# A change to a kernel

A Trainium2 kernel in Tile. Each change is traced through the code before it is run; then its result is given, and at the end why.

## The inputs

From the reference program:

~~~python
kernel_name = 'mk_sandwich_d1_jaxref_r4_da72ca'
_drawn_inputs = setup_inputs
def setup_inputs(seed: int=0):
    np.random.seed(seed)
    _w = jnp.asarray
    def _L0_attn_setup():
        import jax, jax.numpy as jnp
        import numpy as np
        DIM = 256
        DIM_HEAD = 64
        HEADS = DIM // DIM_HEAD
        B, N = (2, 512)
        LN_EPS = 1e-05
        RMS_EPS = 1e-08
        def _rmsnorm(x, gamma):
            d = x.shape[-1]
            norm = jnp.linalg.norm(x, axis=-1, keepdims=True) * d ** (-0.5)
            return x / jnp.maximum(norm, RMS_EPS) * gamma
        def _layernorm(x, gamma, beta):
            mu = jnp.mean(x, axis=-1, keepdims=True)
            var = jnp.var(x, axis=-1, keepdims=True)
            return (x - mu) * jax.lax.rsqrt(var + LN_EPS) * gamma + beta
        key = jax.random.key(seed)
        ks = jax.random.split(key, 8)
        s = DIM ** (-0.5)
        return {'x': jax.random.normal(ks[0], (B, N, DIM), dtype=jnp.float32), 'ln_gamma': jnp.ones((DIM,), jnp.float32), 'ln_beta': jnp.zeros((DIM,), jnp.float32), 'q_gamma': jnp.ones((DIM_HEAD,), jnp.float32), 'k_gamma': jnp.ones((DIM_HEAD,), jnp.float32), 'w_q': jax.random.normal(ks[1], (DIM, DIM), jnp.float32) * s, 'w_k': jax.random.normal(ks[2], (DIM, DIM), jnp.float32) * s, 'w_v': jax.random.normal(ks[3], (DIM, DIM), jnp.float32) * s, 'w_o': jax.random.normal(ks[4], (DIM, DIM), jnp.float32) * s, 'b_o': jnp.zeros((DIM,), jnp.float32)}
    _L0_attn_in = _L0_attn_setup()
    def _L0_ffn_setup():
        import jax, jax.numpy as jnp
        import numpy as np
        B, S, H, E = (2, 2048, 256, 8)
        SCALE = 0.5
        key = jax.random.key(seed)
        k1, k2 = jax.random.split(key)
        x = jax.random.normal(k1, (B, S, H), dtype=jnp.float32)
        gate_w = jax.random.normal(k2, (E, H), dtype=jnp.float32) * 0.02
        coeff = SCALE * (1.0 + 0.05 * jnp.arange(E, dtype=jnp.float32))
        expert_w = coeff[:, None, None] * jnp.eye(H, dtype=jnp.float32)
        return {'x': x, 'gate_w': gate_w, 'expert_w': expert_w}
    _L0_ffn_in = _L0_ffn_setup()
    _d = {'L0_attn_x': _L0_attn_in['x'], 'L0_attn_ln_gamma': _L0_attn_in['ln_gamma'], 'L0_attn_ln_beta': _L0_attn_in['ln_beta'], 'L0_attn_q_gamma': _L0_attn_in['q_gamma'], 'L0_attn_k_gamma': _L0_attn_in['k_gamma'], 'L0_attn_w_q': _L0_attn_in['w_q'], 'L0_attn_w_k': _L0_attn_in['w_k'], 'L0_attn_w_v': _L0_attn_in['w_v'], 'L0_attn_w_o': _L0_attn_in['w_o'], 'L0_attn_b_o': _L0_attn_in['b_o'], 'L0_ffn_gate_w': _L0_ffn_in['gate_w'], 'L0_ffn_expert_w': _L0_ffn_in['expert_w']}
    _x0 = _d['L0_attn_x']
    _d['L0_attn_x'] = jax.random.normal(jax.random.fold_in(jax.random.key(seed), 1), (2, 2048, 256), dtype=_x0.dtype)
    del _x0
    return _d
def setup_inputs(seed=0):
    import zlib
    import numpy as np
    out = dict(_drawn_inputs(seed))
    spreads = {'L0_attn_ln_gamma': (1.0, 0.2),
     'L0_attn_ln_beta': (0.0, 0.1),
     'L0_attn_q_gamma': (1.0, 0.2),
     'L0_attn_k_gamma': (1.0, 0.2),
     'L0_attn_b_o': (0.0, 0.1)}
    factors = {}
    for name, (base, spread) in spreads.items():
        noise = np.random.default_rng([zlib.crc32(name.encode()), seed]).standard_normal(out[name].shape)
        drawn = base * np.exp(spread * noise) if base else spread * noise
        out[name] = jnp.asarray(drawn.astype(out[name].dtype))
    for name, factor in factors.items():
        out[name] = (out[name] * factor).astype(out[name].dtype)
    return out
~~~

## The kernel

This version passes the check below. Parts that the changes do not touch are left out, as marked.

~~~python
from contextlib import ExitStack
import concourse.bass as bass
import concourse.tile as tile
from concourse import mybir
from concourse.masks import make_identity, make_upper_triangular
from concourse._compat import with_exitstack
F32 = mybir.dt.float32
I32 = mybir.dt.int32
U32 = mybir.dt.uint32
AF = mybir.ActivationFunctionType
ALU = mybir.AluOpType
AX = mybir.AxisListType
LN_EPS = 1e-5
RMS_EPS = 1e-8
GAMMA_MAX = 5.0
@with_exitstack
def kernel_body(
    ctx: ExitStack,
    tc: tile.TileContext,
    x: bass.AP,
    ln_gamma: bass.AP,
    ln_beta: bass.AP,
# ... lines 23 to 32 left out
):
    nc = tc.nc
    P = 128
    B, N, D = x.shape
    E = gate_w.shape[0]
    DH = q_gamma.shape[0]
    H = D // DH
    NCH = D // P
    NT = N // P
    NTT = B * NT
    KB = 512
    NKB = N // KB
    QT4 = KB // P
    XG = 4
    HP = P // DH
    const = ctx.enter_context(tc.tile_pool(name="const", bufs=1))
    store = ctx.enter_context(tc.tile_pool(name="store", bufs=1))
# ... lines 50 to 52 left out
    def load_x(g, pool, tag="xg", bufs=2):
        xs[g] = pool.tile([P, XG, D], F32, tag=tag, name=f"x{g}", bufs=bufs)
        nc.sync.dma_start(
            out=xs[g],
            in_=x_f[g * XG * P : (g + 1) * XG * P, :].rearrange("(c p) d -> p c d", p=P),
        )
    def x_tile(t):
        return xs[t // XG][:, t % XG, :]
    gq_all = const.tile([P, DH], F32, tag="gq_all", name="gq_all")
    gk_all = const.tile([P, DH], F32, tag="gk_all", name="gk_all")
# ... lines 63 to 65 left out
    def load_raw(raw, src, name):
        w = raw.tile([P, NCH, D], F32, tag="wraw", name=name)
        nc.scalar.dma_start(out=w, in_=src.rearrange("(c p) i -> p c i", p=P))
        return w
    ident = const.tile([P, P], F32, tag="ident", name="ident")
    make_identity(nc, ident)
    eps = const.tile([P, 1], F32, tag="eps", name="eps")
    nc.gpsimd.memset(eps, LN_EPS)
    mhalf = const.tile([P, 2 * H], F32, tag="mhalf", name="mhalf")
    nc.gpsimd.memset(mhalf, -0.5)
    ones = const.tile([P, 1], F32, tag="ones", name="ones")
    nc.gpsimd.memset(ones, 1.0)
    eidx = const.tile([P, E], F32, tag="eidx", name="eidx")
    for e in range(E):
        nc.gpsimd.memset(eidx[:, e : e + 1], float(e - E))
    g_ln = const.tile([P, NCH], F32, tag="g_ln", name="g_ln")
    b_ln = const.tile([P, NCH], F32, tag="b_ln", name="b_ln")
    nc.gpsimd.dma_start(out=g_ln, in_=ln_gamma.rearrange("(c p) -> p c", p=P))
    nc.gpsimd.dma_start(out=b_ln, in_=ln_beta.rearrange("(c p) -> p c", p=P))
    g_q = const.tile([P, 1], F32, tag="g_q", name="g_q")
    g_k = const.tile([P, 1], F32, tag="g_k", name="g_k")
# ... lines 87 to 89 left out
    bo = const.tile([P, D], F32, tag="bo", name="bo")
    nc.gpsimd.dma_start(out=bo, in_=b_o.partition_broadcast(P))
    gate_raw = const.tile([E, D], F32, tag="gate_raw", name="gate_raw")
    nc.gpsimd.dma_start(out=gate_raw, in_=gate_w)
    gqk = const.tile([P, DH], F32, tag="gqk", name="gqk")
    nc.vector.tensor_tensor(gqk, gq_all, gk_all, ALU.mult)
    gqk2 = const.tile([P, DH], F32, tag="gqk2", name="gqk2")
    nc.vector.tensor_tensor(gqk2, gqk, gqk, ALU.mult)
    gmx2 = const.tile([P, 1], F32, tag="gmx2", name="gmx2")
    nc.vector.tensor_reduce(gmx2, gqk2, AX.X, ALU.max)
    bounded = const.tile([P, 1], I32, tag="bounded", name="bounded")
    nc.vector.tensor_scalar(bounded, gmx2, GAMMA_MAX**2, None, ALU.is_le)
    bound = const.tile([P, 1], F32, tag="bound", name="bound")
    nc.scalar.activation(bound, gmx2, AF.Sqrt, scale=float(DH))
    nbound = const.tile([P, 1], F32, tag="nbound", name="nbound")
    nc.vector.tensor_scalar(nbound, bound, -1.0, None, ALU.mult)
    wqkT = const.tile([P, NCH, 2, D], F32, tag="wqkT", name="wqkT")
    wvT = const.tile([P, NCH, D], F32, tag="wvT", name="wvT")
    woT = const.tile([P, NCH, D], F32, tag="woT", name="woT")
    gateT = const.tile([P, NCH, E], F32, tag="gateT", name="gateT")
    with ExitStack() as s:
        raw = s.enter_context(tc.tile_pool(name="raw_w", bufs=3))
        psum_w = s.enter_context(tc.tile_pool(name="psum_w", bufs=4, space=bass.MemoryType.PSUM))
        def turn_weight(w, dst, name):
            pt = psum_w.tile([P, KB // P, P], F32, tag="ps_w", name=name)
            for ic in range(NCH):
                for oc in range(NCH):
                    nc.tensor.transpose(
                        pt[:, ic * NCH + oc, :], w[:, oc, ic * P : (ic + 1) * P], ident
                    )
            nc.vector.tensor_copy(dst, pt.rearrange("p (i o) c -> p i (o c)", i=NCH))
# ... lines 121 to 129 left out
        pt = psum_w.tile([P, KB // P, P], F32, tag="ps_w", name="pt_gate")
        for ic in range(NCH):
# ... lines 132 to 135 left out
    def choose(small, pg, t, pick=None):
        top = small.tile([P, 1], F32, tag="top", name=f"top{t}")
        nc.vector.tensor_reduce(top, pg, AX.X, ALU.max)
        tied = small.tile([P, E], F32, tag="tied", name=f"tied{t}")
        nc.vector.scalar_tensor_tensor(tied, pg, top, eidx, ALU.is_equal, ALU.mult)
        first = small.tile([P, 1], F32, tag="first", name=f"first{t}")
        nc.vector.tensor_reduce(first, tied, AX.X, ALU.min)
        if pick is None:
            pick = small.tile([P, E], F32, tag="pick", name=f"pick{t}")
        nc.vector.tensor_scalar(pick, eidx, first, None, ALU.is_equal)
        return pick
    def turn_expert(w, pt, dst):
        for ic in range(NCH):
            for oc in range(NCH):
                nc.tensor.transpose(
                    pt[:, ic * NCH + oc, :], w[:, oc, ic * P : (ic + 1) * P], ident
                )
        nc.vector.tensor_copy(dst, pt.rearrange("p (i o) c -> p i (o c)", i=NCH))
    def bounded_path():
        psum = path.enter_context(
            tc.tile_pool(name="psum_b", bufs=1, space=bass.MemoryType.PSUM)
        )
        raw = path.enter_context(tc.tile_pool(name="raw_b", bufs=2))
        small = path.enter_context(tc.tile_pool(name="small_b", bufs=6))
        kv = path.enter_context(tc.tile_pool(name="kv", bufs=2))
        path.enter_context(tc.manual_schedule(engines={mybir.EngineType.PE}))
        wk = path.enter_context(tc.tile_pool(name="wk", bufs=2))
        route = path.enter_context(tc.tile_pool(name="route", bufs=1))
        dram = path.enter_context(
            tc.tile_pool(name="dram", bufs=1, space=bass.MemoryType.DRAM)
        )
        weTd = dram.tile([E, P, NCH, D], F32, tag="weTd", name="weTd")
        before = route.tile([P, P], F32, tag="before", name="before")
        make_upper_triangular(nc, before, 1.0, diag=False)
        allones = route.tile([P, P], F32, tag="allones", name="allones")
        nc.gpsimd.memset(allones, 1.0)
        def ramp(n, step, per_partition, name):
            r = route.tile([P, n], F32, tag=name, name=name)
            nc.gpsimd.iota(
                r,
                [[step, n]],
                base=0,
                channel_multiplier=per_partition,
                allow_small_or_imprecise_dtypes=True,
            )
            return r
        col = ramp(P, 1, 0, "col")
        col128 = ramp(NT + E, P, 0, "col128")
        token = ramp(NT, P, 1, "token")
        def ps_m(name):
            return psum.tile([P, KB], F32, tag="ps_m", name=name, bufs=3)
        def rsqrt(dst, src, scale, shift, op):
            n = src.shape[-1]
            t = small.tile([P, 2 * H], F32, tag="rs_t", name="rs_t")
            nc.gpsimd.tensor_scalar(t[:, :n], src, scale, shift, ALU.mult, op)
            nc.gpsimd.tensor_tensor(dst, t[:, :n], mhalf[:, :n], ALU.pow)
        def moments(src, name):
            st = small.tile([P, nc.vector.BN_STATS_DIM], F32, tag="st", name=f"st_{name}")
            nc.vector.bn_stats(st, src)
            mv = small.tile([P, nc.vector.BN_AGGR_DIM], F32, tag="mv", name=f"mv_{name}")
            nc.vector.bn_aggr(mv, st)
            rs = small.tile([P, 1], F32, tag="rs", name=f"rs_{name}")
            return mv, rs
        def layernorm(dst, src, name):
            mv, rs = moments(src, name)
            rsqrt(rs, mv[:, 1:2], 1.0, LN_EPS, ALU.add)
            nc.vector.tensor_scalar(dst, src, mv[:, 0:1], rs, ALU.subtract, ALU.mult)
        class Batch:
            def __init__(self, b):
                self.b = b
                self.QT = [None] * NKB
                self.done = set()
                self.KT = kv.tile([P, NCH, N], F32, tag="KT", name=f"KT{b}")
                self.V = kv.tile([P, NT, D], F32, tag="V", name=f"V{b}")
        def project(bt, t):
            n = f"{bt.b}_{t}"
            src = x_tile(bt.b * NT + t)
            mv, rs = moments(src, f"a{n}")
            rsqrt(rs, mv[:, 1:2], 1.0 + LN_EPS, LN_EPS * LN_EPS, ALU.add)
            xn = wk.tile([P, D], F32, tag="xn", name=f"xn_{n}")
            nc.vector.tensor_scalar(xn, src, mv[:, 0:1], rs, ALU.subtract, ALU.mult)
            yield
            pt = ps_m(f"pt_x{n}")
            for c in range(NCH):
                nc.tensor.transpose(
                    pt[:, c * P : (c + 1) * P], xn[:, c * P : (c + 1) * P], ident
                )
            xnT = wk.tile([P, NCH, P], F32, tag="xnT", name=f"xnT_{n}")
            for c in range(NCH):
                nc.scalar.activation(
                    xnT[:, c, :],
                    pt[:, c * P : (c + 1) * P],
                    AF.Identity,
                    bias=b_ln[:, c : c + 1],
                    scale=g_ln[:, c : c + 1],
                )
            yield
            pqk = ps_m(f"pqk{n}")
            for c in range(NCH):
                nc.tensor.matmul(
                    pqk,
                    xnT[:, c, :],
                    wqkT[:, c, :, :].rearrange("p a d -> p (a d)"),
                    start=(c == 0),
                    stop=(c == NCH - 1),
                )
            pv = ps_m(f"pv{n}")
            for c in range(NCH):
                nc.tensor.matmul(
                    pv[:, :D],
                    xnT[:, c, :],
                    wvT[:, c, :],
                    start=(c == 0),
                    stop=(c == NCH - 1),
                )
            nc.scalar.copy(bt.V[:, t, :], pv[:, :D])
            sq = wk.tile([P, 2 * D], F32, tag="sq", name=f"sq_{n}", bufs=1)
            nc.scalar.activation(sq, pqk, AF.Square)
            ss = small.tile([P, 2 * H], F32, tag="ss", name=f"ss_{n}")
            nc.vector.tensor_reduce(
                ss, sq.rearrange("p (g d) -> p g d", d=DH), AX.X, ALU.add
            )
            rn = small.tile([P, 2 * H], F32, tag="rn", name=f"rn_{n}")
            rsqrt(rn, ss, 1.0 / DH, RMS_EPS * RMS_EPS, ALU.max)
            qkn = wk.tile([P, 2 * D], F32, tag="qkn", name=f"qkn_{n}")
            nc.vector.tensor_tensor(
                qkn.rearrange("p (g d) -> p g d", d=DH),
                pqk.rearrange("p (g d) -> p g d", d=DH),
                rn.unsqueeze(2).to_broadcast([P, 2 * H, DH]),
                ALU.mult,
            )
            yield
            pt = ps_m(f"pt_qk{n}")
            for c in range(2 * NCH):
                nc.tensor.transpose(
                    pt[:, c * P : (c + 1) * P], qkn[:, c * P : (c + 1) * P], ident
                )
            cols = bass.ts(t, P)
            qb, j = divmod(t, QT4)
            if bt.QT[qb] is None:
                bt.QT[qb] = kv.tile([P, NCH, KB], F32, tag="QT", name=f"QT{n}", bufs=NKB + 1)
            pt3 = pt.rearrange("p (c n) -> p c n", n=P)
            nc.vector.tensor_scalar(
                bt.QT[qb][:, :, bass.ts(j, P)], pt3[:, :NCH, :], g_q, DH**-0.5, ALU.mult, ALU.mult
            )
            nc.scalar.activation(
                bt.KT[:, :, cols], pt3[:, NCH : 2 * NCH, :], AF.Copy, scale=g_k
            )
            bt.done.add(t)
            yield
        def expert_weights(e):
            w = load_raw(raw, expert_w[e], f"we_raw{e}")
            yield
            yield
            wt = raw.tile([P, NCH, D], F32, tag="wraw", name=f"weT{e}")
            turn_expert(w, ps_m(f"pt_we{e}").rearrange("p (a c) -> p a c", c=P), wt)
            nc.sync.dma_start(out=weTd[e], in_=wt)
            yield
        weD = None
        def load_experts():
            nonlocal weD
            weD = kv.tile([P, NCH, E, D], F32, tag="KT", name="weD")
            for e in range(E):
                nc.sync.dma_start(out=weD[:, :, e, :], in_=weTd[e])
            yield
        class Group:
            def __init__(self, name, n):
                self.name, self.T, self.S, self.met = name, n, n + E - 1, 0
                self.picks = route.tile([P, n, E], F32, tag=f"picks{name}", name=f"picks{name}")
                self.pos = route.tile([P, n], U32, tag=f"pos{name}", name=f"pos{name}")
                self.src = route.tile([P, self.S], U32, tag=f"src{name}", name=f"src{name}")
                self.exp = route.tile([P, self.S], I32, tag=f"exp{name}", name=f"exp{name}")
                rows = dict(x2=n * P, x2n=n * P, fn=self.S * P)
                for k, v in rows.items():
                    setattr(self, k, dram.tile([v, D], F32, tag=k + name, name=k + name))
        def order(gr):
            T, S, n = gr.T, gr.S, gr.name
            ps = ps_m(f"rank{n}")
            picks = gr.picks.rearrange("p t e -> p (t e)")
            nc.tensor.matmul(ps[:, : T * E], before, picks, start=True, stop=True)
            nc.tensor.matmul(ps[:, P : P + T * E], allones, picks, start=True, stop=True)
            rank = ps[:, : T * E].rearrange("p (t e) -> p t e", e=E)
            count = ps[:, P : P + T * E].rearrange("p (t e) -> p t e", e=E)
            def te(name):
                return wk.tile([P, NT, E], F32, tag="te", name=f"{name}{n}", bufs=3)[:, :T, :]
# ... lines 321 to 323 left out
            while k < T:
                more = te(f"upto{k}_")
                nc.vector.tensor_copy(more[:, :k, :], upto[:, :k, :])
                nc.vector.tensor_tensor(
                    more[:, k:, :], upto[:, k:, :], upto[:, : T - k, :], ALU.add
                )
                upto = more
                k *= 2
            over = wk.tile([P, E, NT], F32, tag="over", name=f"over{n}", bufs=1)[:, :, :T]
# ... lines 333 to 338 left out
            tiles = small.tile([P, E], F32, tag="tiles", name=f"tiles{n}")
# ... lines 340 to 342 left out
            while k < E:
                more = small.tile([P, E], F32, tag="tiles", name=f"end{k}_{n}")
# ... lines 345 to 348 left out
            start = small.tile([P, E], F32, tag="start", name=f"start{n}")
# ... lines 350 to 357 left out
            pos = small.tile([P, NT], F32, tag="pos", name=f"posf{n}", bufs=1)[:, :T]
# ... lines 359 to 361 left out
            sl = wk.tile([P, NT + E, E - 1], F32, tag="over", name=f"sl{n}", bufs=1)[:, :S, :]
# ... lines 363 to 368 left out
            exp = small.tile([P, NT + E], F32, tag="exp", name=f"expf{n}", bufs=1)[:, :S]
            nc.vector.tensor_reduce(exp, sl, AX.X, ALU.add)
            nc.vector.tensor_copy(gr.exp, exp)
            ge = wk.tile([P, NT, NT + E], F32, tag="ge", name=f"ge{n}", bufs=1)[:, :T, : S + 1]
# ... lines 373 to 378 left out
            t1 = small.tile([P, NT], F32, tag="t1", name=f"t1{n}", bufs=1)[:, :T]
            nc.vector.tensor_reduce(t1, ge, AX.X, ALU.add)
            row = small.tile([P, NT], F32, tag="row", name=f"row{n}", bufs=1)[:, :T]
            nc.vector.tensor_scalar(row, t1, -float(P), float(P), ALU.mult, ALU.add)
            nc.vector.tensor_tensor(row, row, pos, ALU.add)
            ids = wk.tile([P, NT, NT + E], F32, tag="ids", name=f"ids{n}", bufs=1)[:, :T, :S]
            nc.vector.tensor_tensor(ids, ge[:, :, :S], ge[:, :, 1:], ALU.subtract)
            nc.vector.tensor_tensor(
                ids, ids, token[:, :T].unsqueeze(2).to_broadcast([P, T, S]), ALU.mult
            )
            total = None
            for t0 in range(0, T, E):
                inrow = kv.tile([P, XG, D], F32, tag="xg", name=f"inrow{n}_{t0}")
                inrow = inrow.rearrange("p c (h d) -> p (c h) d", d=P)
                nc.vector.tensor_tensor(
                    inrow,
                    row[:, t0 : t0 + E].unsqueeze(2).to_broadcast([P, E, P]),
                    col.unsqueeze(1).to_broadcast([P, E, P]),
                    ALU.is_equal,
                )
                yield
                ps = ps_m(f"src{n}_{t0}")
                for t in range(t0, t0 + E):
                    nc.tensor.matmul(
                        ps[:, :S],
                        inrow[:, t - t0, :],
                        ids[:, t, :],
                        start=(t == t0),
                        stop=(t == t0 + E - 1),
                    )
                if t0 + E < T:
                    part = wk.tile([P, NT + E], F32, tag="part", name=f"part{n}_{t0}")[:, :S]
                else:
                    part = gr.src
                if total is None:
                    nc.vector.tensor_copy(part, ps[:, :S])
                else:
                    nc.vector.tensor_tensor(part, ps[:, :S], total, ALU.add)
# ... lines 417 to 423 left out
        def places(gr, j):
            n = f"{gr.name}{j}"
            xg = wk.tile([P, D], F32, tag="xgath", name=f"xg{n}", bufs=3)
# ... lines 427 to 440 left out
            w = wk.tile([P, NCH, D], F32, tag="wg", name=f"wg{n}", bufs=3)
            nc.sync.dma_start(
                out=w, in_=weTd[bass.ds(e, 1)].rearrange("e p c d -> p (e c) d")
            )
            yield
            yield
            pt = ps_m(f"pt_g{n}")
            for c in range(NCH):
                nc.tensor.transpose(
                    pt[:, c * P : (c + 1) * P], xg[:, c * P : (c + 1) * P], ident
                )
            xT = wk.tile([P, NCH, P], F32, tag="xT", name=f"xT{n}", bufs=3)
            nc.scalar.copy(xT, pt[:, :D].rearrange("p (c n) -> p c n", n=P))
            yield
            pe = ps_m(f"pe{n}")
            for c in range(NCH):
                nc.tensor.matmul(
                    pe[:, :D], xT[:, c, :], w[:, c, :], start=(c == 0), stop=(c == NCH - 1)
                )
            f = wk.tile([P, D], F32, tag="f", name=f"f{n}", bufs=3)
            nc.vector.tensor_tensor(f, pe[:, :D], xg, ALU.add)
            fn = wk.tile([P, D], F32, tag="fn", name=f"fn{n}")
            layernorm(fn, f, f"f{n}")
            nc.sync.dma_start(out=gr.fn[j * P : (j + 1) * P, :], in_=fn)
            yield
        def collect(gr, t):
            n = f"{gr.name}{t}"
            rows = slice(t * P, (t + 1) * P)
            fn = wk.tile([P, D], F32, tag="fg", name=f"fg{n}")
# ... lines 470 to 477 left out
            x2 = wk.tile([P, D], F32, tag="xr", name=f"x2g{n}")
            nc.sync.dma_start(out=x2, in_=gr.x2[rows, :])
            yield
            yield
            o = wk.tile([P, D], F32, tag="o", name=f"og{n}")
            nc.vector.tensor_tensor(o, x2, fn, ALU.add)
            tt = gr.first + t
            nc.sync.dma_start(out=out_f[tt * P : (tt + 1) * P, :], in_=o)
            yield
        def tokens(bt, qb, j, oTs, rts, gr):
            tt = bt.b * NT + qb * QT4 + j
            pys = [ps_m(f"py{tt}_{r}") for r in range(HP)]
            for c in range(NCH):
                for r in range(HP):
                    rows = slice(r * DH, (r + 1) * DH)
                    nc.tensor.matmul(
                        pys[r][:, c * D : (c + 1) * D],
                        oTs[c][rows, bass.ts(j, P)],
                        woT[rows, c, :],
                        start=True,
# ... lines 498 to 500 left out
            for c in range(NCH):
                for r in range(HP):
                    z = wk.tile([P, D], F32, tag="y", name=f"y{tt}_{c}_{r}", bufs=3)
                    nc.vector.scalar_tensor_tensor(
                        z,
                        pys[r][:, c * D : (c + 1) * D],
                        rts[c][:, r * QT4 + j : r * QT4 + j + 1],
                        y,
                        ALU.mult,
                        ALU.add,
                    )
                    y = z
            xr = wk.tile([P, D], F32, tag="xr", name=f"xr{tt}")
            nc.sync.dma_start(out=xr, in_=x_f[tt * P : (tt + 1) * P, :])
            yield
            zn = wk.tile([P, D], F32, tag="zn", name=f"zn{tt}")
            layernorm(zn, y, f"z{tt}")
            x2 = wk.tile([P, D], F32, tag="x2", name=f"x2_{tt}", bufs=4)
            nc.gpsimd.tensor_tensor(x2, xr, zn, ALU.add)
            yield
            x2n = wk.tile([P, D], F32, tag="x2n", name=f"x2n{tt}", bufs=3)
            layernorm(x2n, x2, f"y{tt}")
            if gr:
                rows = slice((tt - gr.first) * P, (tt - gr.first + 1) * P)
                nc.sync.dma_start(out=gr.x2[rows, :], in_=x2)
                nc.sync.dma_start(out=gr.x2n[rows, :], in_=x2n)
            yield
            pt = ps_m(f"pt_f{tt}")
            for c in range(NCH):
                nc.tensor.transpose(
                    pt[:, c * P : (c + 1) * P], x2n[:, c * P : (c + 1) * P], ident
                )
            xT = wk.tile([P, NCH, P], F32, tag="xT", name=f"xT{tt}", bufs=3)
            nc.scalar.copy(xT, pt[:, :D].rearrange("p (c n) -> p c n", n=P))
            yield
            pg = ps_m(f"pg{tt}")
            for c in range(NCH):
                nc.tensor.matmul(
                    pg[:, :E],
                    xT[:, c, :],
                    gateT[:, c, :],
                    start=(c == 0),
                    stop=(c == NCH - 1),
                )
            pick = choose(small, pg[:, :E], tt, gr and gr.picks[:, tt - gr.first, :])
            yield
            if gr:
                gr.met += 1
                if gr.met == gr.T:
                    queue.append((now, order(gr)))
                    queue.sort(key=lambda q: q[0])
                return
            f = x2n
            EB = KB // D
            for g in range(E // EB):
                pe = ps_m(f"pe{tt}_{g}")
                for c in range(NCH):
                    nc.tensor.matmul(
                        pe,
                        xT[:, c, :],
                        weD[:, c, g * EB : (g + 1) * EB, :].rearrange("p e d -> p (e d)"),
                        start=(c == 0),
                        stop=(c == NCH - 1),
                    )
                for i in range(EB):
                    e = g * EB + i
                    z = wk.tile([P, D], F32, tag="f", name=f"f{tt}_{e}", bufs=3)
                    nc.vector.scalar_tensor_tensor(
                        z,
                        pe[:, i * D : (i + 1) * D],
                        pick[:, e : e + 1],
                        f,
                        ALU.mult,
                        ALU.add,
                    )
                    f = z
                if g % 2 == 1:
                    yield
            fn = wk.tile([P, D], F32, tag="fn", name=f"fn{tt}")
            layernorm(fn, f, f"f{tt}")
            o = wk.tile([P, D], F32, tag="o", name=f"o{tt}")
            nc.gpsimd.tensor_tensor(o, x2, fn, ALU.add)
            nc.sync.dma_start(out=out_f[tt * P : (tt + 1) * P, :], in_=o)
            yield
        queue, running = [], []
        def between(now):
            while queue and queue[0][0] <= now:
                running.append(queue.pop(0)[1])
            for g in running[::-1]:
                if next(g, running) is running:
                    running.remove(g)
        batches = [Batch(b) for b in range(B)]
        for t in range(NT):
            queue.append((t, project(batches[0], t)))
        steps = [
            (b, qb, c, kc)
            for b in range(B)
            for qb in range(NKB)
            for c in range(NCH)
            for kc in range(NT)
# ... lines 601 to 607 left out
        PAIR = 2
        def fetch(g):
            load_x(g, kv)
            yield
        for g in range(2, NTT // XG):
            t = g * XG - NT
            queue.append((NT + 3 * (t - 4) if t >= 0 else 0, fetch(g)))
        for e in range(E):
            queue.append((NT + 2 * e, expert_weights(e)))
        for t in range(NT):
            queue.append((NT + 4 + 3 * t, project(batches[1], t)))
        queue.sort(key=lambda q: q[0])
        def ready(i):
            b, qb, c, kc = steps[i]
            return batches[b].done.issuperset({kc, *range(qb * QT4, (qb + 1) * QT4)})
        def scores(i):
            b, qb, c, kc = steps[i]
            bt = batches[b]
            s = psum.tile([P, HP, KB], F32, tag="ps_s", name=f"s{i}", bufs=2)
            for r in range(HP):
                rows = slice(r * DH, (r + 1) * DH)
                nc.tensor.matmul(
                    s[:, r, :],
                    bt.KT[rows, c, bass.ts(kc, P)],
                    bt.QT[qb][rows, c, :],
                    start=True,
                    stop=True,
                )
            p = wk.tile([P, HP, KB], F32, tag="p", name=f"p{i}", bufs=5)
            nc.scalar.activation(p, s, AF.Exp, bias=nbound)
            return p
        def block_sums(i, acc, rt):
            sm = ps_m(f"sm{i}")
            for r in range(HP):
                for j in range(QT4):
                    nc.tensor.matmul(
                        sm[:, r * QT4 + j : r * QT4 + j + 1],
                        acc[:, r, bass.ts(j, P)],
                        ones,
                        start=True,
                        stop=True,
                    )
            nc.vector.reciprocal(rt, sm[:, : HP * QT4])
            yield
        def weigh(i, p):
            nonlocal po, acc, first
            b, qb, c, kc = steps[i]
            if kc == 0:
                po = psum.tile([P, KB], F32, tag="ps_o", name=f"po{i}", bufs=1)
# ... lines 657 to 666 left out
            if kc == 1:
                acc = wk.tile([P, HP, KB], F32, tag="acc", name=f"acc{i}", bufs=2)
# ... lines 669 to 678 left out
        for g in range(len(steps) // PAIR):
# ... lines 680 to 689 left out
            held = ahead
            b, qb, c, kc = steps[mine[-1]]
            if kc == NT - 1:
                oT = wk.tile([P, KB], F32, tag="oT", name=f"oT{g}", bufs=4)
                nc.scalar.copy(oT, po)
                rt = small.tile([P, HP * QT4], F32, tag="rt", name=f"rt{g}")
                queue.append((now, block_sums(g, acc, rt)))
                oTs.append(oT)
                rts.append(rt)
                if c == NCH - 1:
                    tt = b * NT + qb * QT4
                    gr = next((g for g in groups if g.first <= tt < g.first + g.T), None)
                    last = gr and tt + QT4 == gr.first + gr.T
                    gap = 2 if last else 4 if then else 3
                    for j in range(QT4):
                        queue.append(
                            (now + 1 + gap * j, tokens(batches[b], qb, j, oTs, rts, gr))
                        )
                    oTs, rts = [], []
                queue.sort(key=lambda q: q[0])
        while queue or running:
            between(now)
            now += 1
    def general_path():
        psum = path.enter_context(
            tc.tile_pool(name="psum_g", bufs=1, space=bass.MemoryType.PSUM)
        )
        raw = path.enter_context(tc.tile_pool(name="raw_g", bufs=2))
        small = path.enter_context(tc.tile_pool(name="small_g", bufs=4))
        gst = path.enter_context(tc.tile_pool(name="gst", bufs=1))
        weT = gst.tile([P, NCH, E, D], F32, tag="weT", name="weT")
# ... lines 721 to 723 left out
        def ps_s(name):
            return psum.tile([P, KB], F32, tag="ps_s", name=name, bufs=5)
        def ps_t(name):
            return psum.tile([P, KB // P, P], F32, tag="ps_t", name=name, bufs=2)
        def ps_o(name):
            return psum.tile([P, DH], F32, tag="ps_o", name=name, bufs=1)
        def norm_scalars(src, name):
            st = small.tile([P, nc.vector.BN_STATS_DIM], F32, tag="st", name=f"st_{name}")
            nc.vector.bn_stats(st, src)
            mv = small.tile([P, nc.vector.BN_AGGR_DIM], F32, tag="mv", name=f"mv_{name}")
            nc.vector.bn_aggr(mv, st)
            sd = small.tile([P, 1], F32, tag="sd", name=f"sd_{name}")
            nc.scalar.activation(sd, mv[:, 1:2], AF.Sqrt, bias=eps)
            rs = small.tile([P, 1], F32, tag="rsd", name=f"rsd_{name}")
            nc.vector.reciprocal(rs, sd)
            return mv[:, 0:1], rs
        def layernorm(dst, src, name):
            mean, rs = norm_scalars(src, name)
            nc.vector.tensor_scalar(dst, src, mean, rs, ALU.subtract, ALU.mult)
        ys = [gst.tile([P, D], F32, tag=f"y{t}", name=f"y{t}") for t in range(NTT)]
        with ExitStack() as attn_ctx:
            kv = attn_ctx.enter_context(tc.tile_pool(name="kv", bufs=1))
            wk = attn_ctx.enter_context(tc.tile_pool(name="wk", bufs=2))
            def project(b):
                QT = kv.tile([P, NCH, N], F32, tag="QT", name=f"QT{b}")
                KT = kv.tile([P, NCH, N], F32, tag="KT", name=f"KT{b}")
                V = kv.tile([P, NT, D], F32, tag="V", name=f"V{b}")
                xns, qkns = {}, {}
                def norms(t):
                    n = f"{b}_{t}"
                    x1 = wk.tile([P, D], F32, tag="x1", name=f"x1_{n}")
                    layernorm(x1, x_tile(b * NT + t), f"a{n}")
                    xn = wk.tile([P, D], F32, tag="xn", name=f"xn_{n}")
                    layernorm(xn, x1, f"b{n}")
                    xns[t] = xn
                def products(t):
# ... lines 760 to 764 left out
                    xnT = wk.tile([P, NCH, P], F32, tag="xnT", name=f"xnT_{n}")
# ... lines 766 to 792 left out
                    sq = wk.tile([P, 2 * D], F32, tag="sq", name=f"sq_{n}", bufs=1)
                    nc.scalar.activation(sq, pqk, AF.Square)
                    ss = small.tile([P, 2 * H], F32, tag="ss", name=f"ss_{n}")
# ... lines 796 to 798 left out
                    sc = small.tile([P, 2 * H], F32, tag="sc", name=f"sc_{n}")
# ... lines 800 to 802 left out
                    nr = small.tile([P, 2 * H], F32, tag="nr", name=f"nr_{n}")
                    nc.scalar.activation(nr, sc, AF.Sqrt)
                    rn = small.tile([P, 2 * H], F32, tag="rn", name=f"rn_{n}")
                    nc.vector.reciprocal(rn, nr)
                    qkn = wk.tile([P, 2 * D], F32, tag="qkn", name=f"qkn_{n}")
# ... lines 808 to 842 left out
            def attend(b, QT, KT, V):
                osbs = {}
                def scores(qt, h):
                    n = f"{b}_{qt}_{h}"
                    hp, r0 = divmod(h * DH, P)
                    rows = slice(r0, r0 + DH)
                    banks = []
                    mx4 = small.tile([P, NKB], F32, tag="mx4", name=f"mx4_{n}")
                    for c in range(NKB):
                        s = ps_s(f"s{n}_{c}")
                        nc.tensor.matmul(
                            s,
                            QT[rows, hp, bass.ts(qt, P)],
                            KT[rows, hp, bass.ts(c, KB)],
                            start=True,
                            stop=True,
                        )
                        nc.vector.tensor_reduce(mx4[:, c : c + 1], s, AX.X, ALU.max)
                        banks.append(s)
                    nmx = small.tile([P, 1], F32, tag="nmx", name=f"nmx_{n}")
                    nc.vector.tensor_reduce(nmx, mx4, AX.X, ALU.max, negate=True)
                    p = wk.tile([P, N], F32, tag="p", name=f"p_{n}")
                    sum4 = small.tile([P, NKB], F32, tag="sum4", name=f"sum4_{n}")
                    for c in range(NKB):
                        nc.scalar.activation(
                            p[:, bass.ts(c, KB)],
                            banks[c],
                            AF.Exp,
                            bias=nmx,
                            accum_out=sum4[:, c : c + 1],
                        )
                    return p, sum4
                def values(qt, h, p, sum4):
                    n = f"{b}_{qt}_{h}"
                    G = KB // P
                    pT = wk.tile([P, NT, P], F32, tag="pT", name=f"pT_{n}", bufs=1)
                    po = ps_o(f"po{n}")
                    def weigh(g):
                        for j in range(G):
                            kc = g * G + j
                            nc.tensor.matmul(
                                po,
                                pT[:, kc, :],
                                V[:, kc, h * DH : (h + 1) * DH],
                                start=(kc == 0),
                                stop=(kc == NT - 1),
                            )
# ... lines 890 to 900 left out
                    tot = small.tile([P, 1], F32, tag="tot", name=f"tot_{n}")
                    nc.vector.tensor_reduce(tot, sum4, AX.X, ALU.add)
                    rt = small.tile([P, 1], F32, tag="rt", name=f"rt_{n}")
                    nc.vector.reciprocal(rt, tot)
                    if h == 0:
                        osbs[qt] = wk.tile([P, D], F32, tag="osb", name=f"osb_{b}_{qt}")
# ... lines 907 to 909 left out
                def project_out(qt):
# ... lines 911 to 915 left out
                    oT = wk.tile([P, NCH, P], F32, tag="oT", name=f"oT_{n}")
# ... lines 917 to 938 left out
        ffn = path.enter_context(tc.tile_pool(name="ffn", bufs=3))
        x2s, x2ns, banks, picks, fs = {}, {}, {}, {}, {}
        def residual(t):
            zn = ffn.tile([P, D], F32, tag="zn", name=f"zn{t}")
            layernorm(zn, ys[t], f"z{t}")
            x2 = ffn.tile([P, D], F32, tag="x2", name=f"x2_{t}", bufs=5)
            nc.gpsimd.tensor_tensor(x2, x_tile(t), zn, ALU.add)
            x2n = ffn.tile([P, D], F32, tag="x2n", name=f"x2n{t}")
            layernorm(x2n, x2, f"y{t}")
            x2s[t], x2ns[t] = x2, x2n
        def experts(t):
# ... lines 950 to 952 left out
            xT = ffn.tile([P, NCH, P], F32, tag="xT", name=f"xT{t}")
# ... lines 954 to 960 left out
            EB = KB // D
# ... lines 962 to 973 left out
        def combine(t):
            f = x2ns.pop(t)
            pick = picks.pop(t)
            EB = KB // D
            for e in range(E):
                g = ffn.tile([P, D], F32, tag="f", name=f"f{t}_{e}", bufs=4)
# ... lines 980 to 990 left out
        def finish(t):
            fn = ffn.tile([P, D], F32, tag="fn", name=f"fn{t}")
            layernorm(fn, fs.pop(t), f"f{t}")
            o = ffn.tile([P, D], F32, tag="o", name=f"o{t}")
            nc.gpsimd.tensor_tensor(o, x2s.pop(t), fn, ALU.add)
            nc.sync.dma_start(out=out_f[t * P : (t + 1) * P, :], in_=o)
# ... lines 997 to 1010 left out
_INS = [
# ... lines 1012 to 1024 left out
_OUTS = [((2, 2048, 256), "float32")]
def kernel(**inputs):
# ... lines 1027 to 1033 left out
    for name in _INS:
        a = _np.ascontiguousarray(inputs[name])
        arrays[f"in_{name}_dram"] = a
        args.append(nc.dram_tensor(f"in_{name}_dram", a.shape, _mybir.dt.from_np(a.dtype), kind="ExternalInput").ap())
    for i, (shape, dtype) in enumerate(_OUTS):
        dt = _mybir.dt.from_np(_np.dtype(dtype))
        args.append(nc.dram_tensor(f"out_{i}_dram", shape, dt, kind="ExternalOutput").ap())
# ... lines 1041 to 1046 left out
~~~

## The check

Each version is built for the chip and then run in the instruction-level simulator with its race detector on. The run must end, and the outputs must be finite and agree with the reference within bounds. A version can fail by a data race, a semaphore race, a deadlock, NaN or inf, wrong values, a read of memory that it has not written, or a refusal by the build. The simulator fills memory that was never written with NaN and refuses most reads of bytes that still belong to an earlier tile. Tile gives a tile its slot at its first write; tiles of one tag take their slots in the order in which the code first writes them, while other ready work may be reordered; a deadlock over slots is found when the kernel is built. The race detector takes semaphore waits and drains, with what follows from them, as order. Queue order serves between TensorE's matmuls and transposes, except in the row-tile case below; on another engine it does not order a compute instruction's write after an earlier compute instruction's read, whatever the distance. It also counts as data races, when nothing orders them, two engines on one PSUM bank and 32-partition quadrant, reads included; two matmuls from different row tiles of one tiling mode into one bank and quadrant; and two Pool instructions in which different Q7 cores both read or both write the same 16 partitions, the cores being counted from each operand's start partition. A wait on an engine's compute instruction covers its earlier compute instructions. Most reads of SBUF or PSUM bytes last written under another tensor's name are refused, padding included.

## Change 1, to the kernel above

~~~diff
--- before.py
+++ after.py
@@ -184,6 +184,8 @@
         token = ramp(NT, P, 1, "token")
         def ps_m(name):
             return psum.tile([P, KB], F32, tag="ps_m", name=name, bufs=3)
+        def ps_s(name):
+            return psum.tile([P, HP, KB], F32, tag="ps_s", name=name, bufs=2)
         def rsqrt(dst, src, scale, shift, op):
             n = src.shape[-1]
             t = small.tile([P, 2 * H], F32, tag="rs_t", name="rs_t")
@@ -397,6 +399,7 @@
                     ALU.is_equal,
                 )
                 yield
+                yield
                 ps = ps_m(f"src{n}_{t0}")
                 for t in range(t0, t0 + E):
                     nc.tensor.matmul(
@@ -486,12 +489,12 @@
             yield
         def tokens(bt, qb, j, oTs, rts, gr):
             tt = bt.b * NT + qb * QT4 + j
-            pys = [ps_m(f"py{tt}_{r}") for r in range(HP)]
+            pys = ps_s(f"py{tt}")
             for c in range(NCH):
                 for r in range(HP):
                     rows = slice(r * DH, (r + 1) * DH)
                     nc.tensor.matmul(
-                        pys[r][:, c * D : (c + 1) * D],
+                        pys[:, r, c * D : (c + 1) * D],
                         oTs[c][rows, bass.ts(j, P)],
                         woT[rows, c, :],
                         start=True,
@@ -503,7 +506,7 @@
                     z = wk.tile([P, D], F32, tag="y", name=f"y{tt}_{c}_{r}", bufs=3)
                     nc.vector.scalar_tensor_tensor(
                         z,
-                        pys[r][:, c * D : (c + 1) * D],
+                        pys[:, r, c * D : (c + 1) * D],
                         rts[c][:, r * QT4 + j : r * QT4 + j + 1],
                         y,
                         ALU.mult,
@@ -586,7 +589,7 @@
         def between(now):
             while queue and queue[0][0] <= now:
                 running.append(queue.pop(0)[1])
-            for g in running[::-1]:
+            for g in list(running):
                 if next(g, running) is running:
                     running.remove(g)
         batches = [Batch(b) for b in range(B)]
@@ -623,7 +626,7 @@
         def scores(i):
             b, qb, c, kc = steps[i]
             bt = batches[b]
-            s = psum.tile([P, HP, KB], F32, tag="ps_s", name=f"s{i}", bufs=2)
+            s = ps_s(f"s{i}")
             for r in range(HP):
                 rows = slice(r * DH, (r + 1) * DH)
                 nc.tensor.matmul(
@@ -700,7 +703,7 @@
                     tt = b * NT + qb * QT4
                     gr = next((g for g in groups if g.first <= tt < g.first + g.T), None)
                     last = gr and tt + QT4 == gr.first + gr.T
-                    gap = 2 if last else 4 if then else 3
+                    gap = 2 if last else 4 if then else 1
                     for j in range(QT4):
                         queue.append(
                             (now + 1 + gap * j, tokens(batches[b], qb, j, oTs, rts, gr))
~~~

### Trace

1. Hunks, in order.
   - A helper `ps_s(name)` is added: tag `ps_s`, shape [P, HP, KB], bufs=2, in pool `psum_b`.
   - `order` gets a second `yield` between the `inrow` write and the `src` matmuls. It touches `inrow` (kv tag `xg`), `ids`, `row` and `total`.
   - `tokens` takes one `ps_s` tile instead of HP tiles of `ps_m`, and its matmuls write `pys[:, r, c * D : (c + 1) * D]`.
   - The `scalar_tensor_tensor` chain reads the same slices.
   - `between` walks `running` oldest first instead of newest first.
   - `scores` gets its tile through the helper, with the same tag, shape and bufs.
   - The last arm of `gap` falls from 3 to 1.

2. PSUM size and indices. D=256 and DH=64, so H=4, NCH=2, HP=2, KB=512, N=2048, NT=16, E=8. One `ps_s` tile is 2·512 fp32 = 4 KiB, two banks; two of them take 4 banks, `ps_m` 3, `ps_o` 1, in all 8. This is the full PSUM, unchanged. Slice r is bank r, with c=0 at columns 0..255 and c=1 at 256..511. Each matmul output of 256 fp32 stays in one bank.

3. Do different row tiles meet in one bank? `rows = slice(r * DH, (r + 1) * DH)` gives row tile 0 for r=0 and 64 for r=1. In `py`, r=0 writes bank 0 and r=1 bank 1. In `scores`, `s[:, r, :]` has the same mapping, so a slot passing from `s` to `py` keeps row tile r on bank r. The Exp activation also reads the whole of `s` before the slot is released.

4. Does `start=True` for c=1 destroy c=0? By the Trainium skill's PSUM page, the flag clears written-bits of the bank and not the data, and nothing accumulates afterwards. The vector chain reads only columns just written. It could share bank 0 with the c=1 matmul, but that matmul precedes it in code, and both touch the same tile and bank, which Tile serializes. Each read has PSUM as its single tensor input (`y` is in SBUF), and the scalar is a [P, 1] pointer. The operands are legal.

5. Can `py` block TensorE, whose order is manual? It needs a `ps_s` slot, freed when Exp has read an earlier `s`. Exp needs a `p` slot, bufs=5. With PAIR=2, a held pair and an ahead pair make 4 live `p` tiles; the exact placement of `weigh` is in left-out lines. Exp therefore needs no later matmul on that account. `py` is freed by the four vector ops, which need `rts` and `y` slots.

6. Is `rts` written before its first read? `queue.append((now, block_sums(...)))` carries time now, and the first token now + 1. If both are popped in one call, the sort puts `block_sums` first and `list(running)` now runs it first. Its matmuls also precede those of `py` on TensorE. Closed by the queue times: `block_sums` is popped one call before the first token.

7. Iterating over a copy: `running.remove(g)` alters the original only, so no generator is skipped. Items that `tokens` appends go to `queue`, not to `running`.

8. Gap 1: tokens j=0..3 start at t, t+1, t+2, t+3. The steps of an ungrouped one are S1 py/y/xr, S2 x2, S3 x2n, S4 xT, S5 pick, S6 g=0,1, S7 g=2,3, S8 output. Is `xT` (bufs=3) overrun? It lives from S4 to S7. Token 3 writes its own at t+6, and token 0 makes its last read at t+6. Oldest first, token 0's S7 comes first in code, leaving tokens 1 and 2, plus 3: three live. The count holds exactly because of the reversed walk.

9. `x2n` (bufs=3) lives from S3 to S6, since `f = x2n` is read by the first expert op. Token 3 writes at t+5, after token 0's S6 in the same trip: three. `x2` (bufs=4) lives from S2 to S8: four tokens, four slots. Blocks end NCH·NT/PAIR = 16 trips apart, while token 3 ends at t+10. `pick` (bufs=6): at most four.

10. `f` (bufs=3), a chain held over yields. Middle trip t+7: token 0 S8 reads its `f` and frees it; token 1 S7 holds one and adds one, two live; token 2 S6 adds two beside token 1's, three live. Would strict rotation matter? Token 1's S6 at t+6 makes four allocations while token 0 holds its own. Slots come from a free pool as tiles are released, so z3 takes z1's slot once z2 has read it. Feasible in code order.

11. `y` (bufs=3): token 0's S2 reads its last `y` before token 1's S1 starts; in the chain two are live. `xr` (bufs=2) follows the same order. `rt` and `oT` are read in S1 only, so the smaller gap shortens their lives.

12. Could `places` beside such tokens overfill `xT`? Possibly a fourth is wanted. Then one ACT copy waits, holding one `ps_m` slot; the next trip's expert matmuls run through the two others and free an `xT`. One excess tile does not close a cycle. Whether they overlap depends on left-out lines.

13. A previous block with gap 4 beside a new one: the old token 3 starts at t+12 and finishes at t+19. Its `xT` is last read at t+18, the new first one is written at t+19. Its `x2` frees at t+19, when new tokens hold two, with one more to come. These fit.

14. Oldest first for the other generators. `project`: older S2 reads `xn` before the newer S1 writes, so fewer are live. `expert_weights`: w and wt of e make two `wraw`, then e+1 loads at the same trip afterwards: two slots suffice. `fetch` runs well before its `project` (g=5 at 16, used at 32). `done` is set in the same trip as before, so `ready` sees no change between calls.

15. Is there a reader older than its writer in one trip? `weD` is set by `load_experts`, whose queueing is left out. The first token's S6 keeps its time, and only j≥1 move earlier, all after it. `order` is queued once `gr.met == gr.T`, when all picks and `x2n` stores are in the code.

16. The extra `yield` in `order` holds one `inrow` a trip longer in `xg`, bufs=2. For T=16 there are two passes and two added trips. `ids` (bufs=1) would clash only with another group's `order`; blocks end 16 trips apart. `inrow` is still the one written before the yield, and `ps` is allocated after it, so no PSUM tile is carried across. What follows `order` is left out.

17. Weighing: no printed line gives a fault. The riskiest new access is token 3's `xT` write (and the `x2n` one) at gap 1 with three buffers. `for g in list(running)` closes it by placing token 0's last read first. The remaining risk is a slot deadlock through left-out queueing of places and collects. The forecast is that the version passes.

Verdict before the run: it passes the check (chance of passing: 86 in 100).

### Result

The version passed the check. It also gave the right result on a Trainium2 chip.

## Why change 1 passed

A near version failed with a data race:

~~~text
PsumBankConflict: PSUM bank conflict (core 0): PE WRITE(ps_m2_216) and the earlier PE WRITE(ps_m2_216) both use PSUM bank 2, partitions 0-31, and nothing orders them: the earlier instruction is PE instruction #437 and engine PE is only synchronized with PE instructions through #436. PSUM collision: two Tensor Engine matmuls from different row tiles (stationary operands at SBUF partitions 0 and 64, tiling mode 64x128) write the same PSUM bank quadrant (partitions 0-127 and 0-127) without ordering. The PE array runs different row tiles of one tiling mode concurrently; on trn2 this is NRT error 1004 (PSUM_COLLISION) at 4 or more fp32 columns per matmul and silently wrong sums at 1-2 columns.
[cut]
~~~

From that version to this one (the hunks that bear on the fault; 16 others are left out):

~~~diff
--- before.py
+++ after.py
@@ -183,9 +183,8 @@
         col128 = ramp(NT + E, P, 0, "col128")
         token = ramp(NT, P, 1, "token")
-        banks = [psum.tile([P, KB], F32, tag=f"ps_m{i}", name=f"ps_m{i}") for i in range(3)]
-        halves = [b[:, i * D : (i + 1) * D] for i in range(KB // D) for b in banks]
-        def ps_m():
-            halves.append(halves.pop(0))
-            return halves[-1]
+        def ps_m(name):
+            return psum.tile([P, KB], F32, tag="ps_m", name=name, bufs=3)
+        def ps_s(name):
+            return psum.tile([P, HP, KB], F32, tag="ps_s", name=name, bufs=2)
         def rsqrt(dst, src, scale, shift, op):
             n = src.shape[-1]
@@ -499,10 +490,10 @@
         def tokens(bt, qb, j, oTs, rts, gr):
             tt = bt.b * NT + qb * QT4 + j
-            pys = [[ps_m() for r in range(HP)] for c in range(NCH)]
+            pys = ps_s(f"py{tt}")
             for c in range(NCH):
                 for r in range(HP):
                     rows = slice(r * DH, (r + 1) * DH)
                     nc.tensor.matmul(
-                        pys[c][r],
+                        pys[:, r, c * D : (c + 1) * D],
                         oTs[c][rows, bass.ts(j, P)],
                         woT[rows, c, :],
@@ -516,5 +507,5 @@
                     nc.vector.scalar_tensor_tensor(
                         z,
-                        pys[c][r],
+                        pys[:, r, c * D : (c + 1) * D],
                         rts[c][:, r * QT4 + j : r * QT4 + j + 1],
                         y,
~~~

The easiest place to break was `tokens`. Its matmuls take `oTs[c][rows, bass.ts(j, P)]` with `rows` at SBUF partition 0 for r=0 and 64 for r=1, two row tiles. `pys[:, r, c * D : (c + 1) * D]` puts every r=0 output in the first bank of the tile and every r=1 output in the second, whatever c is. `scores` maps r the same way.

The near version drew four halves in turn from three banks. `halves` runs bank 0, 1, 2, 0, 1, 2, so (c,r) = (0,0), (0,1), (1,0), (1,1) land in banks k, k+1, k+2, k. Bank k then gets row tile 0 at c=0 and row tile 64 at c=1, with no wait between them. The message fits: two PE writes to `ps_m2_216`, stationary operands at partitions 0 and 64. It does not name the lines, but in the printed code only the matmuls of `tokens` and `scores` take operands of 64 partitions, and those of `scores` write `ps_s`, so the pair lies in `pys`.

The deciding rule is in the message and on the Trainium skill's PSUM page: different row tiles of one tiling mode may not write one bank and quadrant unordered, and TensorE queue order is not enough. In the kernel before the change, one `ps_m` tile per r kept them apart.

The trace in hindsight. Step 3 decided it: it asks whether two row tiles meet in one bank and closes that with the r-to-bank mapping, which is exactly what the near version lacked. Step 17 nevertheless names the `xT` write as the riskiest access. Its count recomputes: token 0's S7 and token 3's S4 both fall at t+6, older token first, so three tiles. The pass settles that slots suffice in the build for the schedules of steps 8 to 13, and that the extra `yield` does no harm. Steps 5, 12, 13, 15 and 16 leaned on left-out lines (`weigh`, `places`, the group definitions, the queueing of `load_experts`). That gap 1 would fail under the old newest-first walk is not run.

To carry over. When matmuls of one tiling mode whose operands start at different SBUF partitions (row tiles) get new PSUM destinations, list row tile against bank for every (c, r) and check that no bank and quadrant receives two row tiles without a wait or an explicit drain between them.
